# A change to a kernel

A Trainium2 kernel in raw Bass. Each change is traced through the code before it is run; then its result is given, and at the end why.

## The inputs

The reference program's inputs, by name, type and shape:

~~~text
x: float32 [625, 512]
src: int32 [20000]
dst: int32 [20000]
edge_weight: float32 [20000]
node_vec: float32 [625]
L0_gnn_W0_1: float32 [512, 512]
L0_gnn_W1_1: float32 [512, 512]
L0_gnn_b1: float32 [512]
L0_gnn_W0_2: float32 [512, 512]
L0_gnn_W1_2: float32 [512, 512]
L0_gnn_b2: float32 [512]
L0_mix_Wq: float32 [512, 512]
L0_mix_bq: float32 [512]
L0_mix_Wk: float32 [512, 512]
L0_mix_bk: float32 [512]
L0_mix_Wv: float32 [512, 512]
L0_mix_bv: float32 [512]
L0_mix_Wo: float32 [512, 512]
L0_mix_bo: float32 [512]
L0_mix_temperature: float32 [1]
L0_ffn_w_gate: float32 [1408, 512]
L0_ffn_w_up: float32 [1408, 512]
L0_ffn_w_down: float32 [512, 1408]
L1_gnn_W: float32 [1024, 512]
L1_gnn_b: float32 [512]
L1_mix_Wq: float32 [512, 512]
L1_mix_Wkv: float32 [1024, 512]
L1_ffn_Wg: float32 [512, 8]
L1_ffn_W1: float32 [8, 512, 1024]
L1_ffn_b1: float32 [8, 1024]
L1_ffn_W2: float32 [8, 1024, 512]
L1_ffn_b2: float32 [8, 512]
L2_gnn_W1: float32 [512, 1024]
L2_gnn_att_src1: float32 [4, 256]
L2_gnn_att_dst1: float32 [4, 256]
L2_gnn_b1: float32 [1024]
L2_gnn_W2: float32 [1024, 1024]
L2_gnn_att_src2: float32 [4, 256]
L2_gnn_att_dst2: float32 [4, 256]
L2_gnn_b2: float32 [1024]
L2_gnn_fcW: float32 [1024, 512]
L2_gnn_fcb: float32 [512]
L2_mix_Wq: float32 [512, 512]
L2_mix_Wk: float32 [512, 512]
L2_mix_Wv: float32 [512, 512]
L2_mix_Wo: float32 [512, 512]
L2_mix_omega_q: float32 [64, 64]
L2_mix_omega_k: float32 [64, 64]
L2_ffn_Wr: float32 [15, 512]
L2_ffn_br: float32 [15]
L2_ffn_W1: float32 [16, 512, 2048]
L2_ffn_b1: float32 [16, 2048]
L2_ffn_W2: float32 [16, 2048, 512]
L2_ffn_b2: float32 [16, 512]
L3_gnn_weight: float32 [512, 512]
L3_mix_Wq: float32 [512, 512]
L3_mix_bq: float32 [512]
L3_mix_Wk: float32 [512, 512]
L3_mix_bk: float32 [512]
L3_mix_Wv: float32 [512, 512]
L3_mix_bv: float32 [512]
L3_mix_Wo: float32 [512, 512]
L3_mix_bo: float32 [512]
L3_mix_W1: float32 [512, 128]
L3_mix_b1: float32 [128]
L3_mix_W2: float32 [128, 512]
L3_mix_b2: float32 [512]
L3_mix_g1: float32 [512]
L3_mix_be1: float32 [512]
L3_mix_g2: float32 [512]
L3_mix_be2: float32 [512]
L3_ffn_w_up: float32 [128, 512]
L3_ffn_w_down: float32 [512, 128]
~~~

## The kernel

This version passes the check below. Parts that the changes do not touch are left out, as marked.

~~~python
from contextlib import ExitStack
import numpy as np
import concourse.bass as bass
from concourse import mybir
ALU = mybir.AluOpType
ACT = mybir.ActivationFunctionType
AX = mybir.AxisListType
F32 = mybir.dt.float32
F16 = mybir.dt.float16
BF16 = mybir.dt.bfloat16
I32 = mybir.dt.int32
U32 = mybir.dt.uint32
NODES = 625
ROWS = 125
TILES = NODES // ROWS
# ... lines 16 to 20 left out
EDGES = 20000
EDGE_TILES = EDGES // ROWS
QUAD = 4
EDGE_QUADS = EDGE_TILES // QUAD
BANKS = 8
BANK = 512
HEADS, HDIM = 8, 64
# ... lines 28 to 39 left out
ROUND = 1.5 * 2 ** 23
class Signal:
    def __init__(self, sem):
        self.sem, self.count = sem, 0
# ... lines 44 to 46 left out
    def span(self, raises):
# ... lines 48 to 54 left out
        self.psum = ctx.enter_context(nc.psum_tensor("psum", [128, BANKS, BANK], F32))
# ... lines 56 to 69 left out
def turned(rows, cols, source, ident, at=0):
    return ("turn", rows, at, cols, (source, ident))
def fill(nc, bank, products):
    for kind, rows, at, cols, terms in products:
# ... lines 74 to 82 left out
def rows_of(t):
    return slice(t * ROWS, (t + 1) * ROWS)
def chunk(c):
    return slice(c * 128, (c + 1) * 128)
class Scope:
    made = 0
# ... lines 89 to 93 left out
def signals(nc, ctx, tag):
    held = []
    def signal(name):
        held.append(nc.alloc_semaphore(tag + name))
        return held[-1]
    def clear():
        numbers = sorted(sem.num for sem in held)
        for first in numbers:
            if first - 1 not in numbers:
                end = first
                while end in numbers:
                    end += 1
                nc.gpsimd.sem_clear(range(first, end))
        for sem in held:
# ... lines 108 to 124 left out
class RowNorm:
    def __init__(self, core, sb, signal, ones, src, dst, eps=1e-5):
        self.core, self.src, self.dst, self.eps = core, src, dst, eps
# ... lines 128 to 134 left out
        self.moments_taken, self.roots_taken = signal("moments_taken"), signal("roots_taken")
        self.rows_normed = signal("rows_normed")
    def on_vector(self, dve):
        nc, done, y, q = self.core.nc, self.core.vector_done, self.y[:, :], self.q[:, :]
        def step(last):
            last.then_inc(done.sem, 1)
            dve.wait_ge(done.sem, done.up())
# ... lines 142 to 147 left out
        nc.vector.tensor_scalar(self.ve[:, :], self.mv[:, :, 1], self.eps, None, ALU.add).then_inc(self.moments_taken, 1)
        dve.wait_ge(self.roots_taken, 1)
# ... lines 150 to 157 left out
    def on_scalar(self, act):
        nc = self.core.nc
        nc.scalar.activation(self.unused[:, :], self.ones, ACT.Sqrt)
        act.wait_ge(self.moments_taken, 1)
        nc.scalar.activation(self.root[:, :], self.ve[:, :], ACT.Sqrt).then_inc(self.roots_taken, 1)
class GroupNorm:
    def __init__(self, core, sb, signal, ones, src, dst, groups, eps=1e-5, like=None):
        self.core, self.src, self.dst, self.groups, self.eps, self.ones = core, src, dst, groups, eps, ones
# ... lines 166 to 173 left out
        self.moments_taken, self.roots_taken = signal("moments_taken"), signal("roots_taken")
# ... lines 175 to 177 left out
    def on_vector(self, dve, g, last):
        nc, done, (a, b) = self.core.nc, self.core.vector_done, self.groups[g]
        y, q, ve = self.y[:, a:b], self.q[:, a:b], self.ve[:, a:b]
        def step(last):
            last.then_inc(done.sem, 1)
            dve.wait_ge(done.sem, done.up())
# ... lines 184 to 187 left out
        nc.vector.tensor_scalar(ve, self.mv[:, a:b, 1], self.eps, None, ALU.add).then_inc(self.moments_taken, 1)
        dve.wait_ge(self.roots_taken, g + 1)
# ... lines 190 to 199 left out
    def on_scalar(self, act, g):
        a, b = self.groups[g]
        act.wait_ge(self.moments_taken, g + 1)
        self.core.nc.scalar.activation(self.root[:, a:b], self.ve[:, a:b], ACT.Sqrt).then_inc(self.roots_taken, 1)
class TailNorm:
    def __init__(self, core, sb, signal, src, dst, groups, before=None, eps=1e-5):
        self.core, self.src, self.dst, self.groups, self.eps = core, src, dst, groups, eps
# ... lines 207 to 222 left out
    def on_vector(self, dve, g, last):
        nc, done, (a, b) = self.core.nc, self.core.vector_done, self.groups[g]
        y, q, ve, shift = [v[:, a:b] for v in (self.y, self.q, self.ve, self.shift)]
        def step(last):
            last.then_inc(done.sem, 1)
            dve.wait_ge(done.sem, done.up())
# ... lines 229 to 232 left out
        nc.vector.tensor_scalar(ve, self.mv[:, a:b, 1], self.eps, None, ALU.add).then_inc(self.moments_taken, 1)
        dve.wait_ge(self.moments_taken, self.groups_before + g + 1)
        dve.wait_ge(self.roots_taken, self.groups_before + g + 1)
        step(nc.vector.reciprocal(y, self.root[:, a:b]))
        step(nc.vector.scalar_tensor_tensor(out=q, in0=y, scalar=-0.5, in1=ve, op0=ALU.mult, op1=ALU.mult))
        step(nc.vector.tensor_tensor(q, q, y, ALU.mult))
        step(nc.vector.scalar_tensor_tensor(out=y, in0=q, scalar=1.5, in1=y, op0=ALU.add, op1=ALU.mult))
# ... lines 240 to 243 left out
    def take_roots(self, act, g):
        a, b = self.groups[g]
        act.wait_ge(self.moments_taken, self.groups_before + g + 1)
        self.core.nc.scalar.activation(self.root[:, a:b], self.ve[:, a:b], ACT.Sqrt).then_inc(self.roots_taken, 1)
    def on_scalar(self, act, g, first=0):
        act.wait_ge(self.group_scaled, self.groups_before + g + 1)
        a, b = self.groups[g]
        for t in range(max(a, first), b):
            self.core.nc.scalar.activation(self.dst[:, t, :], self.src[:, t, :], ACT.Identity, bias=self.shift[:, t:t + 1],
                                           scale=self.y[:, t:t + 1]).then_inc(self.rows_normed, 1)
def w_view(w):
    return w.rearrange("(c p) n -> p c n", p=128)
def bcast(v, parts=ROWS):
    return v.rearrange("(a n) -> a n", a=1).to_broadcast([parts, v.shape[0]])
def layer0(core, c, d):
# ... lines 259 to 262 left out
    WIN = 32
    WINDOWS = (NODES + WIN - 1) // WIN
# ... lines 265 to 267 left out
    with ExitStack() as ctx:
# ... lines 269 to 278 left out
        temp = sb("temp", [ROWS, 1])
        signal = signals(nc, ctx, "a0_")
# ... lines 281 to 288 stand in the diff
            "gate_landed2", "up_landed0", "up_landed1", "up_landed2", "sized", "compared", "signed", "ternary", "quantised",
            "x_cut", "x_split", "multiplied", "factors_landed"]}
        sem.update({n: core.by_pool[n].sem for n in ("staged0", "staged1", "shares_stored", "down_landed")})
        share_landed = [signal(f"share_landed{j}") for j in range(9)]
        used = [signal(f"one_hots_used{b}") for b in range(QUAD)]
        made = [signal(f"one_hots_made{b}") for b in range(QUAD)]
        with ExitStack() as early:
            sb1 = Scope(nc, early, "a0e_")
# ... lines 297 to 305 stand in the diff
            mod1 = sb1("mod1", [ROWS, EDGE_TILES], BF16)
            piece = sb1("piece", [ROWS, 3, EDGE_TILES], BF16)
            node_i = sb1("node_i", [ROWS, 640], I32)
            node = sb1("node", [ROWS, 640], F16)
            first32 = sb1("first32", [ROWS, WIN], BF16)
# ... lines 311 to 321 stand in the diff
            mv = sb1("mv", [ROWS, TILES, 2])
            ve = sb1("ve", [ROWS, TILES])
            root = sb1("root", [ROWS, TILES])
            y = sb1("y", [ROWS, TILES])
            q = sb1("q", [ROWS, TILES])
# ... lines 327 to 334 stand in the diff
            def staged(n):
                i, t, w, a, b = parts[n]
# ... lines 337 to 339 left out
            LOADS = 2 * WINDOWS
            def load_step(engine, steps, n):
# ... lines 342 to 354 stand in the diff
                    nc.gpsimd.memset(c.ones[:, :], 1.0)
                    nc.gpsimd.memset(c.below[:, :], 0.0)
# ... lines 357 to 363 left out
                    nc.gpsimd.iota(node_i[:, :], [[1, 640]], base=1, channel_multiplier=0)
                    nc.gpsimd.iota(start_i[:, :], [[1, 1]], base=0, channel_multiplier=WIN)
                    nc.gpsimd.memset(zero[:, :], 0.0).then_inc(sem["constants_made"], 1)
# ... lines 367 to 389 left out
                    for k in range(WINDOWS):
# ... lines 391 to 395 left out
                def _(pe):
# ... lines 397 to 401 left out
                    def project(k, t):
                        if t == 0:
# ... lines 404 to 417 stand in the diff
                        pe.wait_ge(sem["normed"], t + 1)
                        for_act(("turn", t), [turned(128, ROWS, c.xn[:, t, chunk(m)], c.ident[0:ROWS, 0:ROWS], at=128 * m)
                                              for m in range(CH)])
                    for t in range(TILES):
                        pe.wait_ge(sem["scalar_freed"], for_scalar.nth(("turn", t)))
                        project("q", t)
                        if t == 0:
# ... lines 425 to 431 stand in the diff
                                             start=True, stop=True).then_inc(sem["spread_filled"], 1)
                        if t >= 2:
                            pe.wait_ge(sem["steps_known"], 1)
                            for n in range(5 * (t - 2), 5 * (t - 1)):
                                load_step(pe, steps, n)
                    for t in range(TILES):
                        project("k", t)
                        for n in range(5 * (t + 3), 5 * (t + 4)):
                            load_step(pe, steps, n)
# ... lines 441 to 469 stand in the diff
                        n = for_scalar.meet(name)
                        act.wait_ge(sem["scalar_filled"], n + 1)
                        return for_scalar.bank(n)
# ... lines 473 to 485 stand in the diff
                        act.wait_ge(sem[f"staged{n % 2}"], 16 * (n // 2 + 1))
                        for g in range(w * (b - a) // 128):
# ... lines 488 to 491 left out
                    act.wait_ge(sem["constants_made"], 1)
                    nc.scalar.activation(warm[:, :], c.ones[0:ROWS, 0:1], ACT.Sqrt)
# ... lines 494 to 502 stand in the diff
                    nc.scalar.activation(col[:, 0, :], cols_i[:, 0, :], ACT.Copy, bias=1.0)
                    act.wait_ge(sem["dst_landed"], 16)
                    nc.scalar.activation(col[:, 1, :], cols_i[:, 1, :], ACT.Copy)
                    act.wait_ge(sem["rows_landed"], 16)
                    nc.scalar.activation(quad[:, :], quad_i[:, :], ACT.Copy).then_inc(sem["iotas_cast"], 1)
# ... lines 508 to 511 left out
                    for t in range(TILES):
                        project("q", t)
                    for t in range(TILES):
                        project("k", t)
                    for k in range(WINDOWS):
                        if k < len(between) and between[k]:
                            if between[k] == ("h", 0):
# ... lines 519 to 532 stand in the diff
                    done = core.vector_done
                    def step(last):
                        last.then_inc(done.sem, 1)
                        dve.wait_ge(done.sem, done.up())
# ... lines 537 to 544 left out
                    nc.vector.tensor_scalar(ve[:, :], mv[:, :, 1], LN_EPS, None, ALU.add).then_inc(sem["moments_taken"], 1)
                    dve.wait_ge(sem["roots_taken"], 1)
                    step(nc.vector.reciprocal(y[:, :], root[:, :]))
                    step(nc.vector.tensor_tensor(q[:, :], y[:, :], y[:, :], ALU.mult))
                    dve.wait_ge(sem["moments_taken"], 1)
                    step(nc.vector.tensor_tensor(q[:, :], q[:, :], ve[:, :], ALU.mult))
                    step(nc.vector.tensor_scalar(q[:, :], q[:, :], -0.5, 1.5, ALU.mult, ALU.add))
                    step(nc.vector.tensor_tensor(y[:, :], y[:, :], q[:, :], ALU.mult))
                    for t in range(TILES):
# ... lines 554 to 584 stand in the diff
                    nc.vector.tensor_copy(piece[:, 0, :], rest[:, 0, :])
                    step(nc.vector.tensor_scalar(col[:, 2, :], col[:, 1, :], 1.0 / WIN, -(WIN / 2 - 0.5) / WIN, ALU.mult,
                                                 ALU.add))
                    nc.vector.tensor_tensor(rest[:, 1, :], rest[:, 0, :], piece[:, 0, :], ALU.subtract)
                    step(nc.vector.tensor_scalar(col[:, 3, :], col[:, 2, :], ROUND, None, ALU.add))
                    nc.vector.tensor_copy(piece[:, 1, :], rest[:, 1, :])
                    step(nc.vector.tensor_scalar(col[:, 2, :], col[:, 3, :], ROUND, None, ALU.subtract))
                    nc.vector.tensor_tensor(rest[:, 2, :], rest[:, 1, :], piece[:, 1, :], ALU.subtract)
                    step(nc.vector.scalar_tensor_tensor(out=col[:, 3, :], in0=col[:, 2, :], scalar=-float(WIN),
# ... lines 594 to 596 left out
                    table = tables[:, :, :].rearrange("p t (a n) -> p t a n", a=4)
                    nc.vector.tensor_tensor(table[:, :, 0, :],
                                            first32[:, :].unsqueeze(1).to_broadcast([ROWS, EDGE_TILES, WIN]),
                                            mod1[:, :].unsqueeze(2).to_broadcast([ROWS, EDGE_TILES, WIN]),
                                            ALU.is_equal).then_inc(sem["targets_made"], 1)
                    steps = ([], [])
                    dve.wait_ge(sem["steps_known"], 1)
# ... lines 604 to 606 left out
                    for a in range(3):
                        last = nc.vector.tensor_tensor(table[:, :, 1 + a, :], table[:, :, 0, :],
                                                       piece[:, a, :].unsqueeze(2).to_broadcast([ROWS, EDGE_TILES, WIN]),
# ... lines 610 to 612 left out
                    for k in range(WINDOWS):
# ... lines 614 to 616 left out
                                load_step(dve, steps, n)
                        last = nc.vector.scalar_tensor_tensor(out=key[:, k, :], in0=col[:, 2, :], scalar=float(k),
# ... lines 619 to 641 stand in the diff
                        sync.dma_start(dst, src).then_inc(sem[name], 16)
                    for i, (t0, t1) in enumerate(X_PARTS):
# ... lines 644 to 647 left out
                    get(quad_i[:, :], d["dst_rows"].rearrange("(r n) -> r n", n=QUAD * ROWS), "rows_landed")
# ... lines 649 to 665 left out
        bias = sb2("bias", [ROWS, 5, DIM])
# ... lines 667 to 698 left out
        def share_slot(n):
            i, k, a, b = pieces[n]
            slot, of = (n % 5, early_slots) if n < EARLY else ((n - EARLY) % 4, late_slots)
            use = n // 5 if n < EARLY else (n - EARLY) // 4
            return of[slot][:, 0:b - a], share_landed[slot if n < EARLY else 5 + slot], 16 * (use + 1)
        def wait_for_weight(engine, n):
            i, k, a, b = pieces[n]
            engine.wait_ge(sem[("gate_landed", "up_landed")[i] + str(a // BANK) if i < 2 else "down_landed"], 16)
# ... lines 707 to 712 left out
        before = len(for_scalar.names)
        for_scalar, for_vector = Turns([core.bank(j) for j in range(4)]), Turns([core.bank(4 + j) for j in range(4)])
        with nc.Block() as block:
# ... lines 716 to 830 left out
            def _(act):
# ... lines 832 to 835 left out
                def keep_h1(m, half):
                    a, b = HALVES[half]
                    nc.scalar.activation(h1T[:, m, a:b], take(("h1", m, a))[:, 0:b - a], ACT.Relu,
                                         bias=b1[:, m:m + 1]).then_inc(sem["scalar_freed"], 1)
# ... lines 840 to 891 left out
                def begin_up(f):
                    for j, (a, b) in enumerate(HALVES):
# ... lines 894 to 897 left out
                        nc.scalar.activation(acc[:, j, 0:b - a], bank[:, 0:b - a], ACT.Copy,
                                             scale=factors[:, f:f + 1]).then_inc(sem["scalar_freed"], 1)
# ... lines 900 to 932 left out
            def _(dve):
                done = core.vector_done
                def step(last):
                    last.then_inc(done.sem, 1)
                    dve.wait_ge(done.sem, done.up())
# ... lines 938 to 990 left out
                nc.vector.tensor_tensor(
                    by_head(qk[:, :, :]), by_head(qkv[:, 2, :, :]),
                    s["f"][:, :].unsqueeze(2).to_broadcast([ROWS, TH, HDIM]), ALU.mult).then_inc(sem["weighed"], 1)
# ... lines 994 to 1049 left out
                def finish_up(f):
                    for j, (a, b) in enumerate(HALVES):
                        sums = acc[:, j, 0:b - a]
                        dve.wait_ge(sem["scalar_freed"], before + for_scalar.nth(("up", f, a, 0)))
                        for k in range(1, CH):
                            nc.vector.scalar_tensor_tensor(
                                out=sums, in0=take(("up", f, a, k))[:, 0:b - a], scalar=factors[:, k * FT + f:k * FT + f + 1],
                                in1=sums, op0=ALU.mult, op1=ALU.add).then_inc(sem["vector_freed"], 1)
# ... lines 1058 to 1077 left out
            def _(sync):
                for i, name in enumerate(["mix_bq", "mix_bk", "mix_bv", "mix_bo", "gnn_b2"]):
                    for lo, hi in ROW_PARTS:
                        sync.dma_start(bias[lo:hi, i, :], bcast(d["L0_" + name], hi - lo)).then_inc(sem["bias_landed"], 16)
# ... lines 1082 to 1113 left out
def layer1_attention(core, c, d, ahead):
    nc = core.nc
    EPS = 1e-6
    with ExitStack() as ctx:
# ... lines 1118 to 1135 left out
        sem = {n: signal(n) for n in [
            "scalar_filled", "scalar_freed", "vector_filled", "vector_freed", "cleared", "wk_landed", "wv_landed",
            "wq_landed", "w_landed", "b_landed", "low_made", "exponents_done", "mapped", "kv_made", "divided",
            "weights_saved", "gate_landed", "gat_landed", "att1_landed", "att2_landed", "att_folded"]}
# ... lines 1140 to 1144 left out
        with nc.Block() as block:
# ... lines 1146 to 1251 left out
            def _(dve):
                done = core.vector_done
                def step(last):
                    last.then_inc(done.sem, 1)
                    dve.wait_ge(done.sem, done.up())
# ... lines 1257 to 1281 left out
                def add_out(t):
                    for j in range(2):
# ... lines 1284 to 1288 left out
                        nc.vector.tensor_tensor(part, view[:, :, 0:128].rearrange("p a (i e) -> p a i e", i=2),
                                                r.unsqueeze(3).to_broadcast([ROWS, 2, 2, HDIM]), ALU.mult).then_inc(
# ... lines 1291 to 1296 left out
                def fold_attention(halves_of_chunks):
                    for _ in range(halves_of_chunks):
# ... lines 1299 to 1307 left out
                        weights = stage[:, k, :] if layer else ahead.W1[:, k, :]
# ... lines 1309 to 1368 left out
            def _(sync):
# ... lines 1370 to 1385 left out
                for lo, hi in ROW_PARTS:
                    sync.dma_start(c.saved_AT[lo:hi], c.AT[lo:hi, :, :]).then_inc(sem["weights_saved"], 16)
# ... lines 1388 to 1391 left out
def layer1_ffn(core, c, d, ahead):
    nc = core.nc
    FT = FF1 // 128
    with ExitStack() as ctx:
# ... lines 1396 to 1400 left out
        S = sb("S", [ROWS, TILES, EXP1])
# ... lines 1402 to 1407 left out
        at = sb("at", [ROWS, TILES, EXP1])
# ... lines 1409 to 1427 left out
        sem = {n: signal(n) for n in [
            "scalar_filled", "scalar_freed", "vector_filled", "vector_freed", "place_made", "less_max", "exponents_done",
            "shares_known", "ranked", "chosen", "b1_landed", "b2_landed", "w1_landed0", "w1_landed1",
            "w2_landed0", "w2_landed1", "rows_stored", "rows_got0", "rows_got1", "rows_added", "loops_added",
            "xn_stored", "picked", "indexed", "rows_in0", "rows_in1"]}
# ... lines 1433 to 1435 left out
        with nc.Block() as block:
# ... lines 1437 to 1559 left out
            def _(act):
# ... lines 1561 to 1582 left out
                def keep_hidden(e):
                    for f in range(FT):
                        nc.scalar.activation(hT[:, f, :], take(("hidden", e, f))[:, 0:TOP1], ACT.Gelu,
                                             bias=b1[:, e, f:f + 1]).then_inc(sem["scalar_freed"], 1)
# ... lines 1587 to 1592 left out
                def keep_masks(t):
                    for s0 in (0, 4):
                        n = min(4, TILES - s0)
                        nc.scalar.activation(
                            masked[:, t, s0 * ROWS:(s0 + n) * ROWS].rearrange("p (t n) -> p t n", n=ROWS),
                            take(("mask", t, s0))[0:ROWS, :].rearrange("p (t n) -> p t n", n=128)[:, 0:n, 0:ROWS],
                            ACT.Relu, scale=-1e30, bias=peak[0:ROWS, :]).then_inc(sem["scalar_freed"], 1)
# ... lines 1600 to 1615 left out
                nc.scalar.activation(S[:, :, :], S[:, :, :], ACT.Exp).then_inc(sem["exponents_done"], 1)
# ... lines 1617 to 1648 left out
            def _(dve):
                done = core.vector_done
                def step(last):
                    last.then_inc(done.sem, 1)
                    dve.wait_ge(done.sem, done.up())
# ... lines 1654 to 1659 left out
                def order(e):
# ... lines 1661 to 1684 left out
                    weights = nc.vector.scalar_tensor_tensor(out=gate[:, :, e], in0=rank[:, 0, :, e], scalar=float(TOP1),
# ... lines 1686 to 1699 left out
                def number(e):
# ... lines 1701 to 1703 left out
                    nc.vector.tensor_scalar(found[:, e % 2, :, 1], got_numbers[:, :, 1], float(ROWS), None, ALU.mult).then_inc(
# ... lines 1705 to 1734 left out
                nc.vector.tensor_tensor(S[:, :, :], S[:, :, :], wide(row), ALU.subtract).then_inc(sem["less_max"], 1)
# ... lines 1736 to 1825 left out
def layer2_attention(core, c, d, ahead):
# ... lines 1827 to 1829 left out
    with ExitStack() as ctx:
# ... lines 1831 to 1833 left out
        bias, bf = arena[0:ROWS, 14756:15780], arena[0:ROWS, 15780:16292]
# ... lines 1835 to 1845 left out
        both = sb("both", [128, 128])
# ... lines 1847 to 1874 left out
        sem = {n: signal(n) for n in [
            "cleared", "scalar_filled", "scalar_freed", "vector_filled", "vector_freed",
            "scored", "tops_taken", "shifts_made", "low_added", "higher_taken", "exponents_done", "weighted",
            "features_made", "kv_made", "heads_divided", "bias1_landed", "bf_landed", "bias_added", "wq_landed",
            "wk_landed", "omega_landed", "wv_landed", "wo_landed", "w20_landed", "w21_landed", "bias2_landed",
            "fc_landed", "weights_back", "rows_filled", "routes_landed"]}
        norm = GroupNorm(core, sb, signal, c.ones[0:ROWS, 0:1], c.x, c.xn, [(0, TILES - 1), (TILES - 1, TILES)])
        for_scalar, for_vector = Turns([core.bank(j) for j in range(4)]), Turns([core.bank(4 + j) for j in range(4)])
        with nc.Block() as block:
# ... lines 1884 to 1904 left out
            def _(pe):
# ... lines 1906 to 1917 left out
                def used(name):
# ... lines 1919 to 1940 left out
                def project(L, j, t):
                    if L:
                        terms = [(outT[:, k, rows_of(t)], W2[j][:, k, :]) for k in range(2 * CH)]
                    else:
                        terms = [(c.xnT[:, k, rows_of(t)], W1[:, k, j * DIM:(j + 1) * DIM]) for k in range(CH)]
                    for_act(("h", L, j, t), [product(ROWS, terms, DIM)])
# ... lines 1947 to 1956 left out
                def shifts(L, hd):
# ... lines 1958 to 2104 left out
            def _(act):
# ... lines 2106 to 2126 left out
                def shifts(L, hd):
# ... lines 2128 to 2135 left out
                    for s in range(TILES):
                        last = nc.scalar.activation(u[:, hd % 2, s, :], lowB, ACT.Identity,
                                                    bias=a_low[:, s, hd:hd + 1])
# ... lines 2139 to 2147 left out
                def query(k, m, a0, b0):
                    bank = take((k, m, a0))
                    nc.scalar.activation(T[k][:, m, a0:b0], bank[:, 0:b0 - a0], ACT.Copy, scale=HDIM ** -0.5)
                    nc.scalar.activation(sq[:, m, a0:b0], bank[:, 0:b0 - a0], ACT.Square,
                                         scale=HDIM ** -0.5).then_inc(sem["scalar_freed"], 1)
                def features(k):
                    for m in range(CH):
                        for a0, b0 in HALVES:
                            nc.scalar.activation(T[k][:, m, a0:b0], take(("project", k, m, a0))[:, 0:b0 - a0],
                                                 ACT.Exp).then_inc(sem["scalar_freed"], 1)
                            nc.scalar.activation(sq[:, m, a0:b0], take(("norm", k, m, a0))[:, 0:b0 - a0], ACT.Exp,
                                                 scale=-0.5).then_inc(sem["scalar_freed"], 1)
# ... lines 2160 to 2242 left out
                def step(last):
                    last.then_inc(done.sem, 1)
                    dve.wait_ge(done.sem, done.up())
# ... lines 2246 to 2436 left out
def layer2_ffn(core, c, d, ahead):
# ... lines 2438 to 2443 left out
    LIST = 64
# ... lines 2445 to 2450 left out
    with ExitStack() as local:
        sb = Scope(nc, local, "e2_")
        spare, used = ahead.W1[:, :, :].rearrange("p c n -> p (c n)"), []
# ... lines 2454 to 2489 left out
        with ExitStack() as inner:
# ... lines 2491 to 2496 left out
            V = sb2("V", [COLS, 5])
# ... lines 2498 to 2601 left out
                        sync.wait_ge(sem["summed"], end)
# ... lines 2603 to 2703 left out
                        last.then_inc(sem["summed"], 1)
# ... lines 2705 to 2723 left out
                    nc.tensor.matmul(small[0:ROWS, 464:464 + EXP2], col("shift")[0:EXP2, :].to_broadcast([EXP2, ROWS]),
                                     c.ident[0:EXP2, 0:EXP2], start=True, stop=True).then_inc(sem["spread"], 1)
# ... lines 2726 to 2862 left out
                        act.wait_ge(sem["summed"], s + 1)
# ... lines 2864 to 2901 left out
                    def step(last):
                        last.then_inc(done.sem, 1)
                        dve.wait_ge(done.sem, done.up())
# ... lines 2905 to 3257 left out
def layer3(core, c, d, out):
# ... lines 3259 to 3265 left out
    with ExitStack() as ctx:
# ... lines 3267 to 3280 left out
        V = sb("V", [ROWS, TILES, DIM])
# ... lines 3282 to 3294 left out
        scale = sb("scale", [128, 2])
# ... lines 3296 to 3310 left out
        sem = {n: signal(n) for n in [
            "scalar_filled", "scalar_freed", "vector_filled", "vector_freed", "cleared", "wq_landed", "wk_landed",
            "wv_landed", "wo_landed", "wg_landed", "gains_landed", "bv_landed", "late_landed", "ffn_landed", "sized",
            "widened", "inverse_made", "flows_kept", "clipped", "exponents_done", "sink_made", "source_made",
            "queries_scaled", "keys_scaled", "kv_made", "attended", "rows_rounded", "hidden_rounded", "tile_done",
            "stored", "gains_folded"]}
# ... lines 3317 to 3577 left out
                def step(last):
                    last.then_inc(done.sem, 1)
                    dve.wait_ge(done.sem, done.up())
# ... lines 3581 to 3679 left out
                step(nc.vector.tensor_tensor(b1[:, :], b1[:, :], take("shift")[:, 0:1], ALU.add))
# ... lines 3681 to 3705 left out
                        nc.vector.tensor_tensor(c.x[:, t, :], c.x[:, t, :], take(("last", t))[0:ROWS, :],
                                                ALU.add).then_inc(sem["vector_freed"], 1)
# ... lines 3708 to 3785 left out
                sync.wait_ge(sem["stored"], 16 * TILES * len(ROW_PARTS))
# ... lines 3787 to 3808 left out
        core = Core(nc, ctx)
# ... lines 3810 to 3814 left out
        c.AT = sb("weights_from_to", [ROWS, TILES, NODES])
        c.CT = sb("edges_from_to", [ROWS, TILES, NODES])
        c.ident = sb("ident", [128, 128])
# ... lines 3818 to 3892 left out
~~~

## The check

Each version is built for the chip and then run in the instruction-level simulator with its race detector on. The run must end, and the outputs must be finite and agree with the reference within bounds. A version can fail by a data race, a semaphore race, a deadlock, NaN or inf, wrong values, a read of memory that it has not written, or a refusal by the build. The simulator fills memory that was never written with NaN and refuses most reads of bytes that still belong to an earlier tile. The race detector takes semaphore waits and drains, with what follows from them, as order. Queue order serves between TensorE's matmuls and transposes, except in the row-tile case below; on another engine it does not order a compute instruction's write after an earlier compute instruction's read, whatever the distance. It also counts as data races, when nothing orders them, two engines on one PSUM bank and 32-partition quadrant, reads included; two matmuls from different row tiles of one tiling mode into one bank and quadrant; and two Pool instructions in which different Q7 cores both read or both write the same 16 partitions, the cores being counted from each operand's start partition. A wait on an engine's compute instruction covers its earlier compute instructions. Most reads of SBUF or PSUM bytes last written under another tensor's name are refused, padding included.

## Change 1, to the kernel above

~~~diff
--- before.py
+++ after.py
@@ -281,8 +281,8 @@
         sem = {n: signal(n) for n in [
             "constants_made", "x_landed0", "x_landed1", "src_landed", "dst_landed", "rows_landed", "weight_landed", "node_landed",
             "targets_made", "wq_landed", "wk_landed", "wv_landed", "w11_landed", "w01_landed", "w12_landed", "wo_landed", "w02_landed",
-            "moments_taken", "roots_taken", "normed", "selector_made", "iotas_cast", "least_taken", "spread_filled",
-            "spans_known", "steps_known", "tables_made", "scalar_filled", "scalar_freed", "summed", "copied", "turned", "stored",
+            "moments_taken", "roots_taken", "normed", "iotas_cast", "least_taken", "spread_filled",
+            "spans_known", "steps_known", "tables_made", "scalar_filled", "scalar_freed", "summed", "added", "stored",
             "scaled", "biased", "squashed", "flows_known", "exponents_done", "weighed", "scaled_h", "bias_landed", "vector_filled",
             "vector_freed", "small_landed",
             "stage_read", "shares_known", "gate_landed0", "gate_landed1",
@@ -297,9 +297,7 @@
             tables = sb1("tables", [ROWS, EDGE_TILES, 4 * WIN], BF16)
             key = sb1("key", [ROWS, WINDOWS, EDGE_TILES])
             ring = sb1("ring", [ROWS, QUAD, 640], BF16)
-            sel = sb1("sel", [128, 2 * WIN])
             warm = sb1("warm", [ROWS, 1])
-            S = sb1("S", [128, 2, NODES])
             cols_i = sb1("cols_i", [ROWS, 2, EDGE_TILES], I32)
             col = sb1("col", [ROWS, 4, EDGE_TILES])
             rest = sb1("rest", [ROWS, 3, EDGE_TILES])
@@ -311,11 +309,11 @@
             zero = sb1("zero", [ROWS, BANK], BF16)
             quad_i = sb1("quad_i", [EDGE_QUADS, QUAD * ROWS], I32)
             quad = sb1("quad", [EDGE_QUADS, QUAD * ROWS])
-            least = sb1("least", [EDGE_QUADS, 2])
+            least = sb1("least", [EDGE_QUADS, 2 * QUAD])
             start_i = sb1("start_i", [WINDOWS, 1], I32)
             start = sb1("start", [WINDOWS, 2])
-            order = sb1("order", [WINDOWS, 2, EDGE_QUADS])
-            inside = sb1("inside", [WINDOWS, 2, EDGE_QUADS])
+            order = sb1("order", [WINDOWS, 2, EDGE_TILES])
+            inside = sb1("inside", [WINDOWS, 2, EDGE_TILES])
             span = sb1("span", [WINDOWS, 2])
             step_i = sb1("step_i", [WINDOWS, 2], I32)
             stats = sb1("stats", [ROWS, TILES, 6])
@@ -327,8 +325,9 @@
             for_scalar = Turns([core.bank(5), core.bank(6), core.bank(7)])
             sums = [core.psum[:, 0:2, :].rearrange("p b n -> p (b n)"), core.psum[:, 2:4, :].rearrange("p b n -> p (b n)")]
             turns = core.bank(4)
-            tables_of = tables[:, :, :].rearrange("p (q b) n -> p q (b n)", b=QUAD)
-            between = [("v", t) for t in range(TILES)] + [None] * (2 * TILES) + [("h", t) for t in range(TILES)]
+            STARTS = EDGE_TILES - QUAD + 1
+            tables_of = [tables[:, b:b + STARTS, :] for b in range(QUAD)]
+            between = [("v", t) for t in range(TILES)] + [None] * (2 * TILES) + [("h", t) for t in range(TILES - 1)]
             natural = [d[f"L0_ffn_w_{k}_rows"].rearrange("(p t) n -> p t n", p=128) for k in ("gate", "up", "down")]
             parts = [(i, t, 2 if t + 2 <= FT else 1, 0, DIM) for i in range(2) for t in range(0, FT, 2)]
             parts += [(2, t, 1, a, b) for t in range(CH) for a, b in ((0, 768), (768, FFN0))]
@@ -342,13 +341,18 @@
                 ends, shifts = steps
                 k = n % WINDOWS
                 if n < WINDOWS:
-                    ends.append(engine.value_load(step_i[k:k + 1, 1:2], min_val=k + 2, max_val=EDGE_QUADS * (k + 1) + 1))
+                    ends.append(engine.value_load(step_i[k:k + 1, 1:2], min_val=QUAD * (k + 1) + 1,
+                                                  max_val=EDGE_TILES * (k + 1) + 1))
                 else:
-                    shifts.append(engine.value_load(step_i[k:k + 1, 0:1], min_val=-EDGE_QUADS * WINDOWS - 1,
-                                                    max_val=EDGE_QUADS))
-            def quad_at(n, shift):
-                return nc.s_assert_within(n + shift, 0, EDGE_QUADS - 1,
-                                          skip_runtime_bounds_check_because="the quads of a window end within EDGE_QUADS")
+                    shifts.append(engine.value_load(step_i[k:k + 1, 0:1], min_val=-EDGE_TILES * WINDOWS - 1,
+                                                    max_val=EDGE_TILES))
+            def tile_at(n, shift):
+                return nc.s_assert_within(n + shift, 0, STARTS - 1,
+                                          skip_runtime_bounds_check_because="the tiles of a window end within EDGE_TILES")
+            def window_sums(k):
+                return sums[k % 2][0:ROWS, 0:TILES * 4 * WIN].rearrange("p (s a n) -> p s a n", s=TILES, a=4)
+            def window_nodes(k):
+                return slice(k * WIN, min((k + 1) * WIN, NODES))
             with nc.Block() as block:
                 @block.gpsimd
                 def _(gp):
@@ -404,14 +408,14 @@
                             pe.wait_ge(sem[landed[k]], 16)
                         for_act((k, t), [product(ROWS, [(c.xnT[:, m, rows_of(t)], W[slot[k]][:, m, :])
                                                         for m in range(CH)], DIM)])
-                    def turn_window(k):
-                        pe.wait_ge(sem["copied"], k + 1)
-                        if k:
-                            pe.wait_ge(sem["stored"], k)
-                        for s in range(TILES):
-                            last = nc.tensor.matmul(turns[0:ROWS, 64 * s:64 * s + 2 * WIN], S[:, k % 2, rows_of(s)],
-                                                    sel[:, :], start=True, stop=True)
-                        last.then_inc(sem["turned"], 1)
+                    def begin_window(k):
+                        if k >= 2:
+                            pe.wait_ge(sem["stored"], k - 1)
+                            pe.wait_ge(sem["added"], k - 1)
+                        nc.tensor.matmul(sums[k % 2][0:ROWS, 0:512], zero[:, 0:ROWS], zero[:, :],
+                                         start=True, stop=False, skip_group_check=True)
+                        nc.tensor.matmul(sums[k % 2][0:ROWS, 512:640], zero[:, 0:ROWS], zero[:, 0:128],
+                                         start=True, stop=False, skip_group_check=True)
                     steps = ([], [])
                     pe.wait_ge(sem["constants_made"], 1)
                     for t in range(TILES):
@@ -425,7 +429,7 @@
                             pe.wait_ge(sem["least_taken"], 1)
                             fill(nc, turns, [turned(WINDOWS, EDGE_QUADS, least[:, i:i + 1].to_broadcast([EDGE_QUADS, WINDOWS]),
                                                     c.ident[0:EDGE_QUADS, 0:EDGE_QUADS], at=i * EDGE_QUADS)
-                                             for i in range(2)]).then_inc(sem["spread_filled"], 1)
+                                             for i in range(2 * QUAD)]).then_inc(sem["spread_filled"], 1)
                         if t == 1:
                             pe.wait_ge(sem["spans_known"], 1)
                             nc.tensor.matmul(turns[0:WINDOWS, 0:1], c.above[0:WINDOWS, 0:WINDOWS], span[:, 1:2],
@@ -441,29 +445,22 @@
                     ends, shifts = steps
                     pe.wait_ge(sem["tables_made"], 1)
                     for k in range(WINDOWS):
-                        if k >= 2:
-                            pe.wait_ge(sem["copied"], k - 1)
-                        nc.tensor.matmul(sums[k % 2][:, 0:512], zero[:, 0:128], zero[:, :],
-                                         start=True, stop=False, skip_group_check=True)
-                        nc.tensor.matmul(sums[k % 2][:, 512:NODES], zero[:, 0:128], zero[:, 0:NODES - 512],
-                                         start=True, stop=False, skip_group_check=True)
+                        begin_window(k)
                         if k < len(between) and between[k]:
                             project(*between[k])
-                        with pe.Fori(ends[k - 1] if k else 1, ends[k], 1) as n:
-                            quad_no = quad_at(n, shifts[k])
+                        with pe.Fori(ends[k - 1] if k else 1, ends[k], QUAD) as n:
+                            tile = tile_at(n, shifts[k])
                             for b in range(QUAD):
-                                weights = tables_of[:, bass.ds(quad_no, 1), 128 * b:128 * (b + 1)].rearrange(
-                                    "p a n -> p (a n)")
+                                targets = tables_of[b][:, bass.ds(tile, 1), :].rearrange("p a n -> p (a n)")
                                 pe.wait_ge(made[b], n)
-                                nc.tensor.matmul(sums[k % 2][:, 0:512], weights, ring[:, b, 0:512],
-                                                 start=False, stop=False, skip_group_check=True)
-                                nc.tensor.matmul(sums[k % 2][:, 512:NODES], weights, ring[:, b, 512:NODES],
-                                                 start=False, stop=False, skip_group_check=True).then_inc(used[b], 1)
-                        nc.tensor.matmul(sums[k % 2][:, 512:NODES], zero[:, 0:128], zero[:, 0:NODES - 512],
+                                for s in range(TILES):
+                                    last = nc.tensor.matmul(sums[k % 2][0:ROWS, 128 * s:128 * (s + 1)],
+                                                            ring[:, b, rows_of(s)], targets,
+                                                            start=False, stop=False, skip_group_check=True)
+                                last.then_inc(used[b], QUAD)
+                        nc.tensor.matmul(sums[k % 2][0:ROWS, 512:640], zero[:, 0:ROWS], zero[:, 0:128],
                                          start=False, stop=True, skip_group_check=True).then_inc(sem["summed"], 1)
-                        if k:
-                            turn_window(k - 1)
-                    turn_window(WINDOWS - 1)
+                    project("h", TILES - 1)
                 @block.scalar
                 def _(act):
                     def take(name):
@@ -473,13 +470,6 @@
                     def project(k, t):
                         dst = hw[:, t, :] if k == "h" else qkv[:, "qkv".index(k), t, :]
                         nc.scalar.activation(dst, take((k, t))[0:ROWS, :], ACT.Copy).then_inc(sem["scalar_freed"], 1)
-                    def store_window(k):
-                        n = min(WIN, NODES - k * WIN)
-                        act.wait_ge(sem["turned"], k + 1)
-                        block5 = turns[0:ROWS, 0:64 * TILES].rearrange("p (s n) -> p s n", n=64)
-                        nc.scalar.activation(c.CT[:, :, k * WIN:k * WIN + n], block5[:, :, 0:n], ACT.Copy)
-                        nc.scalar.activation(c.AT[:, :, k * WIN:k * WIN + n], block5[:, :, WIN:WIN + n],
-                                             ACT.Copy).then_inc(sem["stored"], 1)
                     def sum_group(n):
                         i, t, w, a, b = parts[n]
                         groups = staged(n).rearrange("p (g e) -> p g e", e=128)
@@ -494,9 +484,10 @@
                     nc.scalar.activation(node[:, :], node_i[:, :], ACT.Copy)
                     nc.scalar.activation(first32[:, :], node_i[:, 0:WIN], ACT.Copy)
                     nc.scalar.activation(start[:, 0:1], start_i[:, :], ACT.Copy)
-                    nc.scalar.activation(order[:, 0, :], node_i[0:WINDOWS, 0:EDGE_QUADS], ACT.Copy, bias=float(EDGE_QUADS + 1),
-                                         scale=-1.0)
-                    nc.scalar.activation(order[:, 1, :], node_i[0:WINDOWS, 0:EDGE_QUADS], ACT.Copy)
+                    ranks = node_i[0:WINDOWS, 0:EDGE_TILES].rearrange("p (q b) -> p b q", b=QUAD)
+                    nc.scalar.activation(order[:, 0, :].rearrange("p (b q) -> p b q", b=QUAD), ranks, ACT.Copy,
+                                         bias=float(EDGE_TILES + 1), scale=-1.0)
+                    nc.scalar.activation(order[:, 1, :].rearrange("p (b q) -> p b q", b=QUAD), ranks, ACT.Copy)
                     act.wait_ge(sem["moments_taken"], 1)
                     nc.scalar.activation(root[:, :], ve[:, :], ACT.Sqrt).then_inc(sem["roots_taken"], 1)
                     act.wait_ge(sem["src_landed"], 16)
@@ -519,14 +510,12 @@
                                 act.wait_ge(sem["shares_known"], 1)
                             project(*between[k])
                         act.wait_ge(sem["summed"], k + 1)
-                        if k >= 2:
-                            act.wait_ge(sem["turned"], k - 1)
-                        nc.scalar.activation(S[:, k % 2, :], sums[k % 2][:, 0:NODES], ACT.Copy).then_inc(sem["copied"], 1)
-                        if k:
-                            store_window(k - 1)
+                        at = window_nodes(k)
+                        nc.scalar.activation(c.CT[:, :, at], window_sums(k)[:, :, 0, 0:at.stop - at.start],
+                                             ACT.Copy).then_inc(sem["stored"], 1)
                         for n in range(2 * k, min(2 * k + 2, len(parts))):
                             sum_group(n)
-                    store_window(WINDOWS - 1)
+                    project("h", TILES - 1)
                     act.wait_ge(sem["stored"], WINDOWS)
                 @block.vector
                 def _(dve):
@@ -554,31 +543,33 @@
                         nc.vector.tensor_scalar(c.xn[:, t, :], c.x[:, t, :], mv[:, t, 0:1], y[:, t:t + 1],
                                                 ALU.subtract, ALU.mult).then_inc(sem["normed"], 1)
                     dve.wait_ge(sem["iotas_cast"], 1)
-                    nc.vector.tensor_reduce(least[:, 0:1], quad[:, :], AX.X, ALU.min)
-                    nc.vector.tensor_reduce(least[:, 1:2], quad[:, :], AX.X, ALU.max).then_inc(sem["least_taken"], 1)
+                    by_tile = quad[:, :].rearrange("q (b e) -> q b e", b=QUAD)
+                    nc.vector.tensor_reduce(least[:, 0:QUAD], by_tile, AX.X, ALU.min)
+                    nc.vector.tensor_reduce(least[:, QUAD:2 * QUAD], by_tile, AX.X, ALU.max).then_inc(sem["least_taken"], 1)
                     dve.wait_ge(sem["spread_filled"], 1)
                     nc.vector.tensor_scalar(start[:, 1:2], start[:, 0:1], float(WIN), None, ALU.add).then_inc(done.sem, 1)
                     dve.wait_ge(done.sem, done.up())
-                    step(nc.vector.tensor_scalar(inside[:, 0, :], turns[0:WINDOWS, 0:EDGE_QUADS], start[:, 1:2], None,
+                    step(nc.vector.tensor_scalar(inside[:, 0, :], turns[0:WINDOWS, 0:EDGE_TILES], start[:, 1:2], None,
                                                  ALU.is_lt))
-                    step(nc.vector.scalar_tensor_tensor(out=inside[:, 1, :], in0=turns[0:WINDOWS, EDGE_QUADS:2 * EDGE_QUADS],
+                    step(nc.vector.scalar_tensor_tensor(out=inside[:, 1, :], in0=turns[0:WINDOWS, EDGE_TILES:2 * EDGE_TILES],
                                                         scalar=start[:, 0:1], in1=inside[:, 0, :], op0=ALU.is_ge,
                                                         op1=ALU.mult))
                     step(nc.vector.tensor_tensor(order[:, :, :], order[:, :, :],
-                                                 inside[:, 1, :].unsqueeze(1).to_broadcast([WINDOWS, 2, EDGE_QUADS]),
+                                                 inside[:, 1, :].unsqueeze(1).to_broadcast([WINDOWS, 2, EDGE_TILES]),
                                                  ALU.mult))
                     step(nc.vector.tensor_reduce(span[:, :], order[:, :, :], AX.X, ALU.max))
-                    step(nc.vector.tensor_scalar(span[:, 0:1], span[:, 0:1], -1.0, float(EDGE_QUADS), ALU.mult, ALU.add))
-                    step(nc.vector.tensor_scalar(span[:, 0:1], span[:, 0:1], float(EDGE_QUADS - 1), None, ALU.min))
-                    step(nc.vector.scalar_tensor_tensor(out=span[:, 1:2], in0=span[:, 0:1], scalar=1.0, in1=span[:, 1:2],
-                                                        op0=ALU.add, op1=ALU.max))
-                    nc.vector.tensor_tensor(span[:, 1:2], span[:, 1:2], span[:, 0:1], ALU.subtract).then_inc(
-                        sem["spans_known"], 1)
+                    step(nc.vector.scalar_tensor_tensor(out=span[:, 1:2], in0=span[:, 1:2], scalar=-float(EDGE_TILES),
+                                                        in1=span[:, 0:1], op0=ALU.add, op1=ALU.add))
+                    step(nc.vector.tensor_scalar(span[:, 1:2], span[:, 1:2], 1.0, 1.5, ALU.max, ALU.add))
+                    step(nc.vector.tensor_scalar(span[:, 1:2], span[:, 1:2], 1.0 / QUAD, ROUND, ALU.mult, ALU.add))
+                    nc.vector.tensor_scalar(span[:, 1:2], span[:, 1:2], -ROUND, float(QUAD), ALU.add,
+                                            ALU.mult).then_inc(sem["spans_known"], 1)
                     dve.wait_ge(sem["spans_known"], 1)
+                    step(nc.vector.tensor_tensor(span[:, 0:1], span[:, 0:1], span[:, 1:2], ALU.max))
                     dve.wait_ge(sem["spread_filled"], 2)
-                    nc.vector.tensor_tensor(start[:, 0:1], span[:, 0:1], turns[0:WINDOWS, 0:1], ALU.subtract)
+                    nc.vector.tensor_tensor(start[:, 0:1], span[:, 0:1], turns[0:WINDOWS, 0:1], ALU.add)
                     step(nc.vector.tensor_tensor(start[:, 1:2], span[:, 1:2], turns[0:WINDOWS, 0:1], ALU.add))
-                    nc.vector.tensor_scalar(step_i[:, 0:1], start[:, 0:1], -1.0, None, ALU.add)
+                    nc.vector.tensor_scalar(step_i[:, 0:1], start[:, 0:1], -1.0, float(EDGE_TILES - 1), ALU.mult, ALU.add)
                     nc.vector.tensor_scalar(step_i[:, 1:2], start[:, 1:2], 1.0, None, ALU.add).then_inc(
                         sem["steps_known"], 1)
                     dve.wait_ge(sem["weight_landed"], 16)
@@ -619,23 +610,27 @@
                                                               in1=col[:, 0, :], op0=ALU.is_equal, op1=ALU.mult)
                     step(last)
                     dve.wait_ge(sem["constants_made"], 1)
-                    nc.vector.tensor_copy(sel[:, 0:WIN], c.ident[:, 0:WIN])
-                    step(nc.vector.tensor_tensor(sel[:, WIN:2 * WIN], c.ident[:, WIN:2 * WIN], c.ident[:, 2 * WIN:3 * WIN],
-                                                 ALU.add))
-                    step(nc.vector.tensor_tensor(sel[:, WIN:2 * WIN], sel[:, WIN:2 * WIN], c.ident[:, 3 * WIN:4 * WIN],
-                                                 ALU.add))
                     nc.vector.engine_nop().then_inc(sem["tables_made"], 1)
                     ends, shifts = steps
+                    def add_pieces(k):
+                        at = window_nodes(k)
+                        dve.wait_ge(sem["summed"], k + 1)
+                        nc.vector.tensor_reduce(c.AT[:, :, at],
+                                                window_sums(k)[:, :, 1:4, 0:at.stop - at.start].rearrange("p s a n -> p s n a"),
+                                                AX.X, ALU.add).then_inc(sem["added"], 1)
                     for b in range(QUAD):
                         dve.sem_inc(used[b], 1)
-                    keys_of = key[:, :, :].rearrange("p k (q b) -> p k q b", b=QUAD)
                     for k in range(WINDOWS):
-                        with dve.Fori(ends[k - 1] if k else 1, ends[k], 1) as n:
-                            quad_no = quad_at(n, shifts[k])
+                        with dve.Fori(ends[k - 1] if k else 1, ends[k], QUAD) as n:
+                            tile = tile_at(n, shifts[k])
                             for b in range(QUAD):
                                 dve.wait_ge(used[b], n)
-                                nc.vector.tensor_scalar(ring[:, b, :], node[:, :], keys_of[:, k, bass.ds(quad_no, 1), b],
-                                                        None, ALU.is_equal).then_inc(made[b], 1)
+                                nc.vector.tensor_scalar(ring[:, b, :], node[:, :], key[:, k, b:b + STARTS][:, bass.ds(tile, 1)],
+                                                        None, ALU.is_equal).then_inc(made[b], QUAD)
+                        if k:
+                            add_pieces(k - 1)
+                    add_pieces(WINDOWS - 1)
+                    dve.wait_ge(sem["added"], WINDOWS)
                 @block.sync
                 def _(sync):
                     def get(dst, src, name):
~~~

### Trace

1. Hunks in order.
- Semaphores: "selector_made", "copied", "turned" go; "added" comes.
- `sel` and `S` go; `least` becomes [40, 8]; `order`, `inside` become [20, 2, 160].
- `STARTS` = 157, `tables_of` becomes four shifted views; `between` loses ("h", 4).
- `load_step` bounds change; `tile_at`, `window_sums`, `window_nodes` are new.
- PE: `turn_window` becomes `begin_window`, waiting on "stored" and "added"; 8 transposes into `turns` (bank 4); the loop steps by 4, `ring` is stationary, `used` rises by 4; a trailing `project("h", 4)`.
- ACT: `store_window` goes; `order` is filled in (b, q) order; `c.CT` is copied straight from `sums`; a trailing `project("h", 4)`.
- DVE: per-tile min and max, new span arithmetic, `sel` writes go, `add_pieces` reduces `sums` into `c.AT`, `made` rises by 4.

2. Constants. EDGE_TILES = 160, EDGE_QUADS = 40, WINDOWS = 20, TILES = 5. `sums[0]` covers banks 0 and 1, `sums[1]` banks 2 and 3. `window_sums(k)` takes columns 0:640 as (s, a, n) = 5 × 4 × 32, so column = 128s + 32a + n. Tiles s = 0..3 lie in the first bank, s = 4 (512:640) in the second.

3. Do the transposes fit `turns`? `at=i * EDGE_QUADS` for i up to 7 ends at column 320, inside 512. Columns 0:160 hold minima at column 40b + q, columns 160:320 maxima. `least[:, 0:QUAD]` and `least[:, QUAD:2 * QUAD]` are both written before "least_taken", and PE waits on it. `ranks` gives at (b, q) the value node_i[4q + b] = tile + 1, written to column 40b + q of `order`. The layouts agree.

4. Does the span arithmetic give a count and shift in range? Take a window covering tiles f..l. `span[:, 0]` = 161 − (f + 1) = 160 − f, `span[:, 1]` = l + 1. The sum with −160 gives l + 1 − f = c. Then (max(c, 1) + 1.5)/4 is rounded through ROUND and multiplied by 4. c = 1 gives 0.625 → 4; c = 4 gives 1.375 → 4; c = 5 gives 1.625 → 8; c = 8 gives 2.375 → 8. The count is c rounded up to a multiple of 4, with no tie. `span[:, 0]` becomes max(160 − f, count), so f' = 160 − that and f' + count ≤ 160. With prefix P, shift = 159 − (160 − f' + P) = f' − P − 1 and end = P + count + 1. The first n is P + 1, giving tile f'; the last start is f' + count − 4 ≤ 156 = STARTS − 1. An empty window has c = −160, count 4, f' = 156. The extra tiles carry key 0 for edges outside window k, and `node` starts at 1, so their one-hots are zero.

5. Is the new `max` into `span[:, 0:1]` ordered? `dve.wait_ge(sem["spans_known"], 1)` precedes it, covering the write of `span[:, 1:2]`; PE reads only `span[:, 1:2]`. `step` follows it, ahead of the read by the `add`. Ordered on both sides.

6. Handshake with stride 4. n runs 1, 5, 9, … without a break across windows, since each count is a multiple of 4. `used[b]` starts at 1. DVE at n = 1 passes, `made[b]` = 4; PE waits ≥ 1, passes, `used[b]` = 5. DVE at n = 5 needs 5, `made[b]` = 8; PE at n = 5 needs 5, which 4 does not meet and 8 does. In trip j PE waits for 4j + 1, met only by increment j + 1, at 4j + 4; DVE cannot post the next one before `used[b]` = 4j + 5. Each wait has one increment that meets it.

7. Matmul shapes and accumulation. Stationary `ring[:, b, rows_of(s)]` is [125, 125] bf16, moving `targets` is [125, 128] bf16, output [125, 128] inside one bank. `begin_window` writes zeros with `start=True` over 0:512 and 512:640 on 125 partitions, once per bank. The Trainium skill page "PSUM — Partial Sum Buffer" states that a matmul without the first flag adds where the bit is set, and these zero matmuls set it on every column used later. All 640 columns that ACT and DVE read are written. "summed" rides on the last matmul of the window and covers the earlier ones.

8. Can the new waits form a cycle? PE `begin_window(k)` needs "added" ≥ k − 1, that is `add_pieces(k - 2)`, which DVE issues after its loop k − 1 and which needs "summed" ≥ k − 1. DVE's loop k − 1 needs only `used` from PE trips of windows up to k − 1, all ahead of `begin_window(k)`. For k = 2: DVE ends loop 1, runs `add_pieces(0)` on "summed" ≥ 1, PE proceeds. For k = 19: "added" ≥ 18 comes after DVE loop 18. The tail `add_pieces(19)` needs "summed" = 20, raised before PE's last `project`. `between` now has 19 entries, and PE and ACT both take ("h", 4) after the loop, in the same order. The wait inside `for_act` is among the lines left out. No cycle shows in the printed lines.

9. Is the reuse of `sums[k % 2]` guarded? `pe.wait_ge(sem["stored"], k - 1)` covers ACT's read of window k − 2 and `pe.wait_ge(sem["added"], k - 1)` covers DVE's. Writer against readers is closed, for banks 0 and 1 and for banks 2 and 3.

10. Are the two readers of one window ordered against each other? ACT: `act.wait_ge(sem["summed"], k + 1)`, then the copy of `window_sums(k)[:, :, 0, ...]`. DVE: `dve.wait_ge(sem["summed"], k + 1)`, then the reduce of `window_sums(k)[:, :, 1:4, ...]`. For k = 0 ACT reads columns 0:32, 128:160, …, 512:544 and DVE reads 32:128, 160:256, …, 544:640, both on partitions 0..124 of banks 0 and 1. The columns differ; the banks and all four quadrants are the same. Before the change only ACT read `sums`.

11. Search for a chain between them at k = 0. DVE reaches `add_pieces(0)` after loop 1, having waited on `used` raised by PE trips of window 1 at the latest. PE at that point has waited on no "stored", since `begin_window` waits only for k ≥ 2. PE's `project(("v", 1))` can at most wait on "scalar_freed", and with three banks in `for_scalar` the bank it reuses was freed by an ACT projection issued before the `c.CT` copy of window 0. In the other direction ACT never waits on "added". For a middle window such as k = 8, `between` is None, and DVE knows through `used` of window 9 only "stored" ≥ 8, the copy of window 7, one short of the copy of window 8. For k = 19 both engines are released by "summed" = 20 alone. The same PSUM page states that a ScalarE read and a VectorE read on one bank and quadrant collide even at disjoint columns, and the check counts such a pair as a data race. The suspicion holds for every window.

12. Remaining places. The reduce has one PSUM input and writes `c.AT` in SBUF as [125, 5, n] from [125, 5, n, 3]; for k = 19, n = 625 − 608 = 17, so all 625 columns of `c.AT` and `c.CT` are written. `dve.wait_ge(sem["added"], WINDOWS)` completes the `c.AT` writes before the block ends. Any raise of the removed "selector_made" would sit in lines left out. SBUF: `S` frees 5000 bytes per partition and `sel` 256, while `order` and `inside` gain 960 each, so use falls.

13. Weighing. The shapes, indices, handshake and writer-against-reader orders close, and no refusal by the build shows in the printed lines. The fault found is the unordered pair of ACT's `c.CT` copy and DVE's `add_pieces` reduce on the same PSUM banks and quadrants. No wait links them on any schedule, so the detector should report it at window 0, banks 0 and 1, ahead of any comparison of values. The forecast is a data race by PSUM bank conflict.

Verdict before the run: it fails with a data race (chance of passing: 4 in 100).

### Result

The version failed with a data race.

~~~text
PsumBankConflict: PSUM bank conflict (core 0): DVE READ(psum) and the earlier Activation READ(psum) both use PSUM bank 0, partitions 0-31, and nothing orders them: the earlier instruction is Activation instruction #27 and engine DVE is only synchronized with Activation instructions through #24.
Prior Instruction I-1915 : ACT Activation wait:S[a0_summed]>=1 out=[dt.float32@1_edges_from_to_set:[[3125, 125], [625, 5], [1, 32]]] in=[dt.float32@psum_set:[[4096, 125], [128, 5], [1, 32]], 0, 1, 0] func=ActivationFunctionType.Copy  update:S[a0_stored]++1
Current Instruction I-2680 : DVE TensorReduce wait:S[a0_summed]>=1 out=[dt.float32@1_weights_from_to_set:[[3125, 125], [625, 5], [1, 32]]] in=[dt.float32@psum_set+32:[[4096, 125], [128, 5], [1, 32], [32, 3]]] op=AluOpType.add axis=AxisListType.X  update:S[a0_added]++1
~~~

## Trying a fix

Steps 10 and 11 found it: I-1915 is ACT's `c.CT` copy of window 0 (instruction #27), I-2680 DVE's reduce, synchronized only through #24. Bank 0 needs these reads ordered. A "stored" wait in `add_pieces` supplies that for every window; no other printed pair repeats the slip.

~~~diff
--- before.py
+++ after.py
@@ -616,4 +616,5 @@
                         at = window_nodes(k)
                         dve.wait_ge(sem["summed"], k + 1)
+                        dve.wait_ge(sem["stored"], k + 1)
                         nc.vector.tensor_reduce(c.AT[:, :, at],
                                                 window_sums(k)[:, :, 1:4, 0:at.stop - at.start].rearrange("p s a n -> p s n a"),
~~~

The copy of window k raises "stored" to k + 1, so each reduce follows it; `begin_window` already holds later copies from those banks behind "added". The new risk is a cycle: `add_pieces(k - 1)` follows loop k and needs ACT's copy of window k - 1, which needs "summed" at k and, through `begin_window(k - 1)`, at most "added" from earlier windows, never this reduce or DVE's later trips in the printed lines. A fault hidden behind the first conflict, such as in values, remains possible but less likely. Chance of passing: 87 in 100.

The patched version passed the check.

The run confirms that the added wait orders the two reads for the inputs of the check, with no deadlock or second fault; the patched version was not run on a chip. The patch cures the fault. It gives up the overlap of copy and reduce within one window. The "summed" wait in `add_pieces` and PE's "stored" wait in `begin_window` are now implied by other waits, so both could go.

## Why change 1 failed

Two engines that use one PSUM bank and quadrant at the same time collide, reads against reads and disjoint columns included, as the Trainium skill page "PSUM — Partial Sum Buffer" states. The check counts such a pair as a data race when nothing orders it. In the earlier kernel's printed lines ScalarE alone read `sums`, so no such pair of readers arose there.

A chip would meet the fault whenever the two reads use one bank at the same time (not run): that page reports `PSUM_COLLISION`, status 1004 and mostly wrong read data.

The trace in hindsight. The forecast before the first run was right. Steps 10 and 11 decided it and hold: both readers wait on "summed" alone, and no chain links them.

Step 11 rested on left-out lines for the wait inside `for_act`, taking three banks to mean that `project(("v", 1))` waits on an older projection. The message's synchronization only through #24 confirms that no chain reached the copy. Step 8 rested on the same wait, and step 12 on an unseen "selector_made". The patched version adds only a wait, so its run settles those doubts in the simulator for the inputs of the check, and it bears out the arithmetic of steps 3, 4 and 6 for them.

To carry over. When a change lets two engines read or write one PSUM bank, as in splitting an evacuation between ScalarE and VectorE, check that a chain of waits puts one access after the other's completion or that they use different banks or quadrants. A shared wait on the matmul and disjoint columns do not order them.
